# A change to a kernel

A Trainium2 kernel in Tile for eight cores. Each change is traced through the code before it is run; then its result is given, and at the end why.

## The inputs

From the reference program:

~~~python
kernel_name = 'mk_adaln_d1_jaxref_r8_846b46'
_drawn_inputs = setup_float32
def setup_float32(seed: int=0):
    np.random.seed(seed)
    _w = jnp.asarray
    def _L0_attn_setup():
        import jax, jax.numpy as jnp
        import numpy as np
        N_FILTERS = 128
        N_HEADS = 16
        key = jax.random.key(0)
        k1, k2, k3 = jax.random.split(key, 3)
        x = jax.random.normal(k1, (8, 128, N_FILTERS), dtype=jnp.float32)
        w_qkv = jax.random.normal(k2, (N_FILTERS, N_FILTERS * 3), dtype=jnp.float32) * (0.02 / N_FILTERS) ** 0.5
        w_out = jax.random.normal(k3, (N_FILTERS, N_FILTERS), dtype=jnp.float32) * (0.02 / N_FILTERS) ** 0.5
        return {'x': x, 'w_qkv': w_qkv, 'w_out': w_out}
    _L0_attn_in = _L0_attn_setup()
    def _L0_ffn_setup():
        import jax, jax.numpy as jnp
        import numpy as np
        TOP_K = 2
        EPS = 1e-20
        def _moe(x, w_router, w_gate, w_up, w_down):
            B, S, D = x.shape
            E = w_router.shape[1]
            xf = x.reshape(-1, D)
            T = xf.shape[0]
            scores = jax.nn.softmax(xf @ w_router, axis=-1)
            topk_w, topk_idx = jax.lax.top_k(scores, TOP_K)
            topk_w = topk_w / (jnp.sum(topk_w, axis=-1, keepdims=True) + EPS)
            comb = jnp.zeros((T, E), dtype=xf.dtype).at[jnp.arange(T)[:, None], topk_idx].set(topk_w)
            g = jnp.einsum('td,edh->eth', xf, w_gate)
            u = jnp.einsum('td,edh->eth', xf, w_up)
            h = jax.nn.silu(g) * u
            out_e = jnp.einsum('eth,ehd->etd', h, w_down)
            y = jnp.einsum('etd,te->td', out_e, comb)
            return y.reshape(B, S, D)
        key = jax.random.key(0)
        ks = jax.random.split(key, 5)
        B, S, D, E, H = (2, 256, 128, 8, 176)
        sd = 1.0 / np.sqrt(D)
        sh = 1.0 / np.sqrt(H)
        return {'x': jax.random.normal(ks[0], (B, S, D), dtype=jnp.float32), 'w_router': jax.random.normal(ks[1], (D, E), dtype=jnp.float32) * sd, 'w_gate': jax.random.normal(ks[2], (E, D, H), dtype=jnp.float32) * sd, 'w_up': jax.random.normal(ks[3], (E, D, H), dtype=jnp.float32) * sd, 'w_down': jax.random.normal(ks[4], (E, H, D), dtype=jnp.float32) * sh}
    _L0_ffn_in = _L0_ffn_setup()
    _L0_c = _w((lambda *s: np.random.randn(*s).astype(np.float32) * 0.05)(8, 128))
    _L0_wmod = _w((lambda *s: np.random.randn(*s).astype(np.float32) * 0.05)(128, 6 * 128) * 128 ** (-0.5))
    _d = {'L0_attn_x': _L0_attn_in['x'], 'L0_attn_w_qkv': _L0_attn_in['w_qkv'], 'L0_attn_w_out': _L0_attn_in['w_out'], 'L0_ffn_w_router': _L0_ffn_in['w_router'], 'L0_ffn_w_gate': _L0_ffn_in['w_gate'], 'L0_ffn_w_up': _L0_ffn_in['w_up'], 'L0_ffn_w_down': _L0_ffn_in['w_down'], 'L0_c': _L0_c, 'L0_wmod': _L0_wmod}
    _x0 = _d['L0_attn_x']
    _d['L0_attn_x'] = jax.random.normal(jax.random.fold_in(jax.random.key(0), 1), (8, 512, 128), dtype=_x0.dtype)
    del _x0
    return _d
def setup_float32(seed=0):
    import zlib
    import numpy as np
    out = dict(_drawn_inputs(seed))
    spreads = {}
    factors = {'L0_attn_w_qkv': 22.25, 'L0_attn_w_out': 22.821}
    for name, (base, spread) in spreads.items():
        noise = np.random.default_rng([zlib.crc32(name.encode()), seed]).standard_normal(out[name].shape)
        drawn = base * np.exp(spread * noise) if base else spread * noise
        out[name] = jnp.asarray(drawn.astype(out[name].dtype))
    for name, factor in factors.items():
        out[name] = (out[name] * factor).astype(out[name].dtype)
    return out
def setup_inputs():
    return {k: jnp.asarray(v).astype(jnp.bfloat16) for k, v in setup_float32(0).items()}
~~~

## The kernel

This version passes the check below.

~~~python
from contextlib import ExitStack
import concourse.bass as bass
from concourse import mybir
from concourse.kernels.custom_comms.operand import get_peer_info
from concourse.libnrt import PhysicalAddress, logical_to_physical_core_id
F32 = mybir.dt.float32
BF16 = mybir.dt.bfloat16
ACT = mybir.ActivationFunctionType
OP = mybir.AluOpType
PSUM = bass.MemoryType.PSUM
N = 512
D = 128
H = 16
E = 8
HID = 176
NJ = E * HID // 128
EPS = 1e-5
SCALE = 128.0 ** -0.5
LIMIT = (60.0 / SCALE) ** 2
def input_shard_spec():
    mesh = ("core_a", "core_b", "hbm")
    return {"L0_attn_x": (mesh, None, None), "L0_c": (mesh, None)}
def pieces():
    out = []
    for j in range(NJ):
        lo, hi = j * 128, (j + 1) * 128
        for e in range(lo // HID, (hi - 1) // HID + 1):
            a, b = max(lo, e * HID), min(hi, (e + 1) * HID)
            out.append((j, e, a - lo, b - lo, a - e * HID, b - e * HID))
    return out
CHUNKS = ((0, 0, 128), (1, 0, 128), (2, 0, 128), (3, 0, 128))
SHIPS = ((0, 3), (3, 4))
SPRIO = 4
SPREAD = 2
OTHER = {
    100, 104, 121, 158, 174, 175, 225, 232, 235, 236, 237, 244, 272, 288, 294, 295, 296,
}
ORDER = (
    0, 70, 2, 71, 4, 72, 1, 5, 7, 3, 73, 8, 10, 74, 6, 75, 11, 13, 77, 9, 78, 76, 14, 79, 16, 12, 80, 17, 19, 15,
    299, 81, 82, 20, 22, 83, 18, 105, 84, 23, 21, 113, 25, 125, 114, 106, 126, 85, 28, 115, 26, 127, 93, 107, 29,
    128, 24, 108, 94, 129, 109, 31, 130, 87, 131, 110, 34, 132, 116, 32, 133, 101, 27, 111, 95, 134, 35, 102, 300,
    96, 135, 37, 30, 136, 97, 38, 40, 137, 86, 103, 138, 36, 33, 88, 98, 104, 112, 43, 41, 89, 139, 119, 147, 90,
    44, 91, 99, 92, 140, 42, 46, 39, 120, 100, 148, 142, 45, 49, 47, 117, 179, 180, 149, 50, 181, 150, 52, 151,
    182, 118, 141, 183, 48, 163, 53, 55, 121, 155, 143, 184, 185, 51, 164, 152, 122, 58, 54, 56, 186, 156, 187,
    165, 153, 123, 124, 188, 166, 144, 59, 61, 154, 189, 157, 145, 62, 159, 190, 64, 167, 160, 191, 158, 192, 57,
    60, 168, 193, 67, 171, 65, 161, 169, 68, 162, 170, 146, 194, 66, 201, 206, 63, 172, 195, 202, 69, 203, 207,
    211, 239, 240, 204, 208, 196, 212, 241, 242, 205, 216, 209, 243, 197, 217, 210, 252, 245, 173, 213, 218, 244,
    246, 198, 253, 247, 214, 254, 248, 219, 174, 221, 215, 249, 256, 199, 226, 220, 222, 250, 257, 255, 200, 227,
    251, 175, 223, 228, 283, 267, 275, 258, 224, 176, 285, 229, 269, 225, 268, 277, 276, 287, 259, 177, 271, 270,
    231, 178, 230, 260, 261, 278, 279, 262, 232, 272, 233, 284, 273, 274, 280, 282, 281, 234, 263, 286, 235, 264,
    288, 291, 290, 289, 265, 236, 266, 237, 292, 238, 293, 301, 294, 295, 296, 297, 298, 302,
)
class Op:
    def __init__(self, eng, dur, deps, emit, prio, takes=False, shared=False, alt=None):
        self.alt = alt
        self.eng, self.dur, self.deps, self.emit, self.prio, self.takes = eng, dur, deps, emit, prio, takes
        self.shared = shared
        self.start = self.end = None
        self.freed_by = None
def kernel(tc, ins, outs):
    nc = tc.nc
    x_d, c_d = ins["L0_attn_x"], ins["L0_c"]
    out = outs[0]
    with ExitStack() as st:
        cp = st.enter_context(tc.tile_pool(name="const", bufs=1))
        wk = st.enter_context(tc.tile_pool(name="work", bufs=4))
        pp = st.enter_context(tc.tile_pool(name="probs", bufs=3))
        ps_s = st.enter_context(tc.tile_pool(name="ps_s", bufs=2, space=PSUM))
        ps_av = st.enter_context(tc.tile_pool(name="ps_av", bufs=1, space=PSUM))
        ps_m = st.enter_context(tc.tile_pool(name="ps_m", bufs=3, space=PSUM))
        xs = cp.tile([128, 4, D], BF16, name="xs")
        nc.sync.dma_start(out=xs[:], in_=x_d[0].rearrange("(p j) d -> p j d", p=128))
        cT = cp.tile([128, 1], BF16, name="cT")
        nc.scalar.dma_start(out=cT[:], in_=c_d[:, :].rearrange("o k -> k o"))
        wmod = cp.tile([128, 6 * D], BF16, name="wmod")
        nc.scalar.dma_start(out=wmod[:], in_=ins["L0_wmod"][:, :])
        wqkv = cp.tile([128, 3 * D], BF16, name="wqkv")
        nc.sync.dma_start(out=wqkv[:], in_=ins["L0_attn_w_qkv"][:, :])
        wo = cp.tile([128, D], BF16, name="wo")
        nc.sync.dma_start(out=wo[:], in_=ins["L0_attn_w_out"][:, :])
        wr = cp.tile([128, E], BF16, name="wr")
        nc.sync.dma_start(out=wr[:], in_=ins["L0_ffn_w_router"][:, :])
        wg = cp.tile([128, E, HID], BF16, name="wg")
        nc.sync.dma_start(out=wg[:], in_=ins["L0_ffn_w_gate"].rearrange("e d h -> d e h"))
        wu = cp.tile([128, E, HID], BF16, name="wu")
        nc.sync.dma_start(out=wu[:], in_=ins["L0_ffn_w_up"].rearrange("e d h -> d e h"))
        ET = mybir.EngineType
        st.enter_context(tc.manual_schedule(engines={ET.PE, ET.Activation, ET.DVE, ET.Pool}))
        junk = cp.tile([128, 512], BF16, name="junk")
        nc.vector.memset(junk[:], 0.0)
        ident = cp.tile([128, 128], BF16, name="ident")
        nc.gpsimd.memset(ident[:], 1.0)
        nc.gpsimd.affine_select(out=ident[:], in_=ident[:], pattern=[[-1, 128]], compare_op=OP.is_equal,
                                fill=0.0, base=0, channel_multiplier=1)
        nhalf = cp.tile([128, 4], F32, name="nhalf")
        nc.gpsimd.memset(nhalf[:], -0.5)
        mask = cp.tile([128, 8], F32, name="mask")
        nc.gpsimd.memset(mask[:], 1.0)
        nc.gpsimd.affine_select(out=mask[:], in_=mask[:], pattern=[[-8, 8]], compare_op=OP.is_ge,
                                fill=0.0, base=0, channel_multiplier=1)
        nc.gpsimd.affine_select(out=mask[:], in_=mask[:], pattern=[[8, 8]], compare_op=OP.is_ge,
                                fill=0.0, base=7, channel_multiplier=-1)
        ind = cp.tile([128, 8], F32, name="ind")
        nc.gpsimd.memset(ind[:], 1.0)
        nc.gpsimd.affine_select(out=ind[:], in_=ind[:], pattern=[[-1, 8]], compare_op=OP.is_equal,
                                fill=0.0, base=-64, channel_multiplier=1)
        blk = cp.tile([64, 32], BF16, name="blk")
        nc.gpsimd.memset(blk[:], 0.0)
        nc.gpsimd.tensor_copy(out=blk[:, 0:8], in_=mask[0:64, :])
        P = pieces()
        qT = cp.tile([128, 2, N], BF16, name="qT")
        nc.vector.memset(qT[64:128], 0.0)
        kT = cp.tile([128, 2, N], BF16, name="kT")
        nc.vector.memset(kT[64:128], 0.0)
        wd = cp.tile([128, len(P), D], BF16, name="wd")
        vt = cp.tile([128, 4, H, 9], BF16, name="vt")
        tc_ = cp.tile([128, 1], F32, name="tc_")
        nc.scalar.activation(out=tc_[:], in_=cT[:], func=ACT.Tanh, scale=0.5)
        ch = cp.tile([128, 1], F32, name="ch")
        nc.gpsimd.tensor_scalar(out=ch[:], in0=cT[:], scalar1=0.5, scalar2=None, op0=OP.mult)
        s1 = cp.tile([128, 128], BF16, name="s1")
        nc.scalar.activation(out=s1[:], in_=tc_[:].to_broadcast([128, 128]), func=ACT.Identity, scale=ch[:], bias=ch[:])
        warm = ps_s.tile([128, 512], F32, tag="s", name="warm")
        for i in range(7):
            nc.tensor.matmul(warm[:], lhsT=junk[:, 0:128], rhs=junk[:], start=True, stop=True)
        pmod = ps_m.tile([128, 512], F32, tag="m", name="pmod")
        for j in range(6):
            nc.tensor.matmul(pmod[:, j:j + 1], lhsT=wmod[:, j * D:(j + 1) * D], rhs=s1[:, 0:1], start=True, stop=True)
        for i, j in enumerate((2, 5)):
            nc.tensor.matmul(pmod[:, 128 * (i + 1):128 * (i + 2)], lhsT=s1[:], rhs=wmod[:, j * D:(j + 1) * D],
                             start=True, stop=True)
        for i in range(2):
            nc.tensor.matmul(warm[:], lhsT=junk[:, 0:128], rhs=junk[:], start=True, stop=True)
        st1 = cp.tile([128, 4, 6], F32, name="st1")
        mv1 = cp.tile([128, 4, 2], F32, name="mv1")
        ve1 = cp.tile([128, 4], F32, name="ve1")
        rs1 = cp.tile([128, 4], F32, name="rs1")
        for u in range(2):
            for t in (2 * u, 2 * u + 1):
                nc.vector.bn_stats(out=st1[:, t, :], in_=xs[:, t, :])
            for t in (2 * u, 2 * u + 1):
                nc.vector.bn_aggr(out=mv1[:, t, :], in_=st1[:, t, :])
            sl = slice(2 * u, 2 * u + 2)
            nc.vector.tensor_scalar(out=ve1[:, sl], in0=mv1[:, sl, 1], scalar1=EPS, scalar2=None, op0=OP.add)
            nc.gpsimd.tensor_tensor(out=rs1[:, sl], in0=ve1[:, sl], in1=nhalf[:, sl], op=OP.pow)
        xn = cp.tile([128, 4, D], BF16, name="xn1")
        ptr = [ps_m.tile([128, 256], BF16, tag="m", name="ptr") for _ in range(2)]
        modT = cp.tile([128, 6], F32, name="modT")
        m1 = cp.tile([128, 6], F32, name="m1")
        for t in range(4):
            if t == 2:
                nc.vector.tensor_copy(out=modT[:], in_=pmod[:, 0:6])
                nc.vector.tensor_scalar(out=m1[:], in0=modT[:], scalar1=1.0, scalar2=None, op0=OP.add)
            nc.vector.tensor_scalar(out=xn[:, t, :], in0=xs[:, t, :], scalar1=mv1[:, t, 0:1], scalar2=rs1[:, t:t + 1],
                                    op0=OP.subtract, op1=OP.mult)
            nc.tensor.transpose(ptr[t // 2][:, t % 2 * 128:(t % 2 + 1) * 128], xn[:, t, :], ident[:])
            for i in range((0, 2, 0, 3)[t]):
                nc.tensor.matmul(warm[:], lhsT=junk[:, 0:128], rhs=junk[:], start=True, stop=True)
        pm = cp.tile([128, 256], F32, name="pm")
        nc.scalar.copy(out=pm[:], in_=pmod[:, 128:384])
        hT = cp.tile([128, N], BF16, name="hT")
        nc.scalar.activation(out=hT[:, 0:256], in_=ptr[0][:], func=ACT.Identity, scale=m1[:, 1:2],
                             bias=modT[:, 0:1])
        nc.vector.tensor_scalar(out=hT[:, 256:512], in0=ptr[1][:], scalar1=m1[:, 1:2], scalar2=modT[:, 0:1],
                                op0=OP.mult, op1=OP.add)
        km = cp.tile([128, H, N], BF16, name="km")
        def mask_k(h):
            nc.vector.tensor_scalar(out=km[:, h, :], in0=kT[:, h // 8, :], scalar1=mask[:, h % 8:h % 8 + 1],
                                    scalar2=ind[:, h % 8:h % 8 + 1], op0=OP.mult, op1=OP.add)
        def project_qk(base, hf, name):
            t = ps_m.tile([128, 512], F32, tag="m", name=name)
            nc.tensor.matmul(t[0:64, :], lhsT=wqkv[:, base + hf * 64:base + (hf + 1) * 64], rhs=hT[:], start=True, stop=True)
            return t
        pk = project_qk(D, 0, "pk0")
        nc.vector.tensor_copy(out=kT[0:64, 0, :], in_=pk[0:64, :])
        pq = project_qk(0, 0, "pq0")
        nc.scalar.copy(out=qT[0:64, 0, :], in_=pq[0:64, :])
        for h in range(2):
            mask_k(h)
        pv = ps_m.tile([128, 512], F32, tag="m", name="pv")
        for t in range(4):
            nc.tensor.matmul(pv[:, t * 128:(t + 1) * 128], lhsT=hT[:, t * 128:(t + 1) * 128], rhs=wqkv[:, 2 * D:3 * D],
                             start=True, stop=True)
        nc.gpsimd.memset(vt[:, :, :, 8:9], 1.0)
        nc.gpsimd.memset(wd[:], 0.0)
        for i, (j, e, a, b, ha, hb) in enumerate(P):
            nc.sync.dma_start(out=wd[a:b, i, :], in_=ins["L0_ffn_w_down"][e, ha:hb, :])
        nc.scalar.copy(out=vt[:, :, :, 0:8], in_=pv[:].rearrange("p (t h e) -> p t h e", t=4, h=H))
        pk1 = project_qk(D, 1, "pk1")
        pq1 = project_qk(0, 1, "pq1")
        nc.scalar.copy(out=qT[0:64, 1, :], in_=pq1[0:64, :])
        C = 128
        HG = 2
        NG = H // HG
        NC = N // C
        wgf = wg[:].rearrange("p e h -> p (e h)")
        wuf = wu[:].rearrange("p e h -> p (e h)")
        gab = cp.tile([128, 256], F32, name="gab")
        sgn = cp.tile([128, 256], F32, name="sgn")
        wog = cp.tile([128, D], BF16, name="wog")
        gbh = cp.tile([128, 128], F32, name="gbh")
        wdg = cp.tile([128, len(P), D], BF16, name="wdg")
        sg, avs = {}, {}
        bank = ps_av.tile([128, 512], F32, name="bank")
        groups = [(ci, g) for ci, (_, _, n) in enumerate(CHUNKS) for g in range(H * n // 256)]
        def scores(G, s=None):
            ci, g = groups[G]
            tj, p0, n = CHUNKS[ci]
            hg = 256 // n
            if s is None:
                s = ps_s.tile([128, hg, 4, n], F32, tag="s", name="s")
            for i in range(hg):
                h = g * hg + i
                for kb in range(4):
                    nc.tensor.matmul(s[:, i, kb, :], lhsT=km[:, h, kb * 128:(kb + 1) * 128],
                                     rhs=qT[:, h // 8, tj * 128 + p0:tj * 128 + p0 + n], start=True, stop=True)
            sg[G] = s
        def probs(G, p=None):
            n = CHUNKS[groups[G][0]][2]
            p = p or pp.tile([128, 256 // n, 4, n], BF16, tag="p", name="p")
            nc.scalar.activation(out=p[:], in_=sg[G][:], func=ACT.Exp, scale=SCALE)
            sg[G] = p
        def values(G):
            ci, g = groups[G]
            n = CHUNKS[ci][2]
            hg = 256 // n
            if g == 0:
                avs[ci] = bank[0:n, 0:H * 9].rearrange("p (h e) -> p h e", h=H)
            for i in range(hg):
                h = g * hg + i
                for kb in range(4):
                    nc.tensor.matmul(avs[ci][:, h, :], lhsT=sg[G][:, i, kb, :], rhs=vt[:, kb, h, :],
                                     start=(kb == 0), stop=(kb == 3))
        sq = cp.tile([64, 2, 2, N], BF16, name="sq")
        safe = cp.tile([1, 1], mybir.dt.int32, name="safe")
        def square(i, hf):
            src = (qT, kT)[i]
            nc.gpsimd.tensor_tensor(out=sq[:, i, hf, :], in0=src[0:64, hf, :], in1=src[0:64, hf, :], op=OP.mult)
        def gates():
            nc.gpsimd.tensor_scalar(out=sgn[:], in0=pm[:], scalar1=0.0, scalar2=2.0, op0=OP.is_ge, op1=OP.mult)
            nc.gpsimd.tensor_scalar(out=sgn[:], in0=sgn[:], scalar1=-1.0, scalar2=None, op0=OP.add)
            nc.gpsimd.tensor_tensor(out=gab[:], in0=pm[:], in1=sgn[:], op=OP.mult)
            nc.gpsimd.tensor_scalar(out=gab[:], in0=gab[:], scalar1=0.25, scalar2=None, op0=OP.max)
            nc.gpsimd.tensor_tensor(out=gab[:], in0=gab[:], in1=sgn[:], op=OP.mult)
            nc.gpsimd.tensor_tensor(out=wog[:], in0=wo[:], in1=gab[:, 0:128], op=OP.mult)
            nc.gpsimd.tensor_scalar(out=gbh[:], in0=gab[:, 128:256], scalar1=0.5, scalar2=None, op0=OP.mult)
        def opening():
            mask_k(4)
            mask_k(5)
            square(1, 0)
            square(0, 0)
            square(0, 1)
            yield
            mask_k(6)
            mask_k(7)
            nc.vector.tensor_copy(out=kT[0:64, 1, :], in_=pk1[0:64, :])
            square(1, 1)
            yield
            mask_k(8)
            mask_k(9)
            gates()
            yield
            mask_k(10)
            mask_k(11)
            mask_k(12)
            mask_k(13)
            pn = ps_m.tile([128, N], F32, tag="m", name="pn")
            for i in range(2):
                for hf in range(2):
                    r = 32 * (2 * i + hf)
                    nc.tensor.matmul(pn[r:r + 32, :], lhsT=blk[:], rhs=sq[:, i, hf, :], start=True, stop=True)
            nrm = cp.tile([128, 1], BF16, name="nrm")
            nc.vector.tensor_reduce(out=nrm[:], in_=pn[:], axis=mybir.AxisListType.X, op=OP.max)
            yield
            mask_k(14)
            mask_k(15)
            pw = ps_m.tile([1, 128], F32, tag="m", name="pw")
            nc.tensor.matmul(pw[:], lhsT=nrm[:], rhs=ident[:], start=True, stop=True)
            row = cp.tile([1, 128], F32, name="row")
            nc.vector.tensor_copy(out=row[:], in_=pw[:])
            both = cp.tile([1, 64], F32, name="both")
            nc.vector.tensor_tensor(out=both[:], in0=row[:, 0:64], in1=row[:, 64:128], op=OP.mult)
            peak = cp.tile([1, 1], F32, name="peak")
            nc.vector.tensor_reduce(out=peak[:], in_=both[:], axis=mybir.AxisListType.X, op=OP.max)
            nc.vector.tensor_scalar(out=safe[:], in0=peak[:], scalar1=LIMIT, scalar2=None, op0=OP.is_le)
            yield
        neg = cp.tile([128, 2, 4, 128], BF16, name="neg")
        def with_row_max(flag, s1_):
            with tc.If(flag < 1):
                s0 = sg[NG]
                nc.vector.memset(neg[:], 0.0)
                for hf in range(2):
                    with tc.For_i(0, 8, 1) as j:
                        for qb in range(4):
                            full = (s0, s1_)[qb // 2][:].rearrange("p a b c -> p (a b c)")[:, (qb % 2) * N:(qb % 2 + 1) * N]
                            nc.tensor.matmul(full, lhsT=qT[:, hf, qb * 128:(qb + 1) * 128],
                                             rhs=km[:, bass.ds(j + 8 * hf, 1), :].rearrange("p a n -> p (a n)"),
                                             start=True, stop=True)
                            nc.vector.tensor_reduce(out=neg[:, hf, qb, bass.ds(j + 64, 1)], in_=full,
                                                    axis=mybir.AxisListType.X, op=OP.max)
                nc.vector.tensor_scalar(out=neg[:], in0=neg[:], scalar1=-1.0, scalar2=None, op0=OP.mult)
                for hf in range(2):
                    pt = ps_m.tile([128, N], BF16, tag="m", name="pt")
                    for qb in range(4):
                        nc.tensor.transpose(pt[:, qb * 128:(qb + 1) * 128], neg[:, hf, qb, :], ident[:])
                    nc.vector.tensor_copy(out=qT[64:128, hf, :], in_=pt[64:128, :])
                redo = cp.tile([128, HG, 4, C], BF16, name="redo")
                for hf in range(2):
                    with tc.For_i(0, 8 // HG, 1) as g:
                        for i in range(HG):
                            h = g * HG + (8 * hf + i)
                            for kb in range(4):
                                nc.tensor.matmul(
                                    s0[:, i, kb, :],
                                    lhsT=km[:, bass.ds(h, 1), kb * 128:(kb + 1) * 128].rearrange("p a n -> p (a n)"),
                                    rhs=qT[:, hf, 0:C], start=True, stop=True)
                        nc.scalar.activation(out=redo[:], in_=s0[:], func=ACT.Exp, scale=SCALE)
                        for i in range(HG):
                            h = g * HG + (8 * hf + i)
                            for kb in range(4):
                                nc.tensor.matmul(
                                    avs[0][:, bass.ds(h, 1), :].rearrange("p a n -> p (a n)"), lhsT=redo[:, i, kb, :],
                                    rhs=vt[:, kb, bass.ds(h, 1), :].rearrange("p a n -> p (a n)"),
                                    start=(kb == 0), stop=(kb == 3))
                for G in (NG - 2, NG - 1):
                    p = sg[G]
                    scores(G, s1_)
                    probs(G, p)
                scores(NG, s0)
        scores(0)
        mask_k(2)
        mask_k(3)
        scores(1)
        q = opening()
        for G in range(NG):
            probs(G)
            if G == NG - 2:
                flag = nc.values_load(safe[0:1, 0:1], min_val=0, max_val=1)
            next(q, None)
            if G == NG - 2:
                hot = ps_m.tile([128, 512], F32, tag="m", name="hot")
                nc.tensor.matmul(hot[:], lhsT=junk[:, 0:128], rhs=junk[:], start=True, stop=True)
            if G < NG - 1:
                scores(G + 2)
            if G < NG - 2:
                values(G)
        nc.tensor.matmul(hot[:], lhsT=junk[:, 0:128], rhs=junk[:], start=True, stop=True)
        spare = ps_s.tile([128, HG, 4, C], F32, tag="s", name="spare")
        with_row_max(flag, spare)
        values(NG - 2)
        scores(NG + 1, spare)
        values(NG - 1)
        na = sum(n == 128 for _, _, n in CHUNKS)
        recv = cp.tile([128, 8, na, D], BF16, name="recv")
        ysb = cp.tile([128, na, D], BF16, name="ysb")
        recv2 = cp.tile([64, 8, 2, D], BF16, name="recv2")
        ysb2 = cp.tile([64, 2, D], BF16, name="ysb2")
        ops, before, downs = [], {}, []
        def op(eng, dur, deps, emit, prio, takes=False, shared=False, alt=None):
            o = Op(eng, dur, deps, emit, prio, takes, shared, alt)
            ops.append(o)
            return o
        def finish(ci, av_done):
            tj, p0, C = CHUNKS[ci]
            T = {}
            w = C / 128
            def new(pool, shape, dt, name, **kw):
                T[name] = pool.tile(shape, dt, tag=name + str(C), name=name, **kw)
                return T[name]
            chain, late = ci * 0.01, 20 + ci
            prio = chain
            res = xs[:, tj, :]
            po, pa = bank[:, 144:208].bitcast(BF16), bank[0:C, 208:336]
            pt, pr = bank[:, 336:400].bitcast(BF16), bank[0:C, 400:408]
            def e_rl():
                new(wk, [C, H, 1], F32, "rl")
                nc.vector.reciprocal(out=T["rl"][:], in_=avs[ci][:, :, 8:9])
            def e_o():
                new(wk, [C, H, 8], BF16, "o")
                nc.vector.tensor_tensor(out=T["o"][:], in0=avs[ci][:, :, 0:8], in1=T["rl"][:].to_broadcast([C, H, 8]),
                                        op=OP.mult)
            def e_to():
                nc.tensor.transpose(po[:, 0:C], T["o"][:].rearrange("p h e -> p (h e)"), ident[0:C, 0:C])
            last = ci == len(CHUNKS) - 1
            def e_oT(eng):
                new(wk, [128, C], BF16, "oT")
                if eng == "ACT":
                    nc.scalar.copy(out=T["oT"][:], in_=po[:, 0:C])
                else:
                    nc.vector.tensor_copy(out=T["oT"][:], in_=po[:, 0:C])
            def e_pa():
                nc.tensor.matmul(pa, lhsT=ident[0:C, 0:C], rhs=res, start=True, stop=False)
                nc.tensor.matmul(pa, lhsT=T["oT"][:], rhs=wog[:], start=False, stop=True)
            def e_x1(eng):
                new(wk, [C, D], F32, "x1")
                if eng == "ACT":
                    nc.scalar.copy(out=T["x1"][:], in_=pa)
                else:
                    nc.vector.tensor_copy(out=T["x1"][:], in_=pa)
            def e_bn():
                new(wk, [C, 6], F32, "st2")
                nc.vector.bn_stats(out=T["st2"][:], in_=pa)
            def e_ag():
                new(wk, [C, 2], F32, "mv2")
                nc.vector.bn_aggr(out=T["mv2"][:], in_=T["st2"][:])
            def e_ve():
                new(wk, [C, 1], F32, "ve2")
                nc.vector.tensor_scalar(out=T["ve2"][:], in0=T["mv2"][:, 1:2], scalar1=EPS, scalar2=None, op0=OP.add)
            def e_rs():
                new(wk, [C, 1], F32, "rs2")
                nc.gpsimd.tensor_tensor(out=T["rs2"][:], in0=T["ve2"][:], in1=nhalf[0:C, 0:1], op=OP.pow)
            def e_xn():
                new(wk, [C, D], BF16, "xn2")
                nc.vector.tensor_scalar(out=T["xn2"][:], in0=T["x1"][:], scalar1=T["mv2"][:, 0:1], scalar2=T["rs2"][:],
                                        op0=OP.subtract, op1=OP.mult)
            def e_pt():
                nc.tensor.transpose(pt[:, 0:C], T["xn2"][:], ident[0:C, 0:C])
            def e_h2(eng):
                new(wk, [128, C], BF16, "h2")
                if eng == "ACT":
                    nc.scalar.activation(out=T["h2"][:], in_=pt[:, 0:C], func=ACT.Identity, scale=m1[:, 4:5],
                                         bias=modT[:, 3:4])
                    return
                nc.vector.tensor_scalar(out=T["h2"][:], in0=pt[:, 0:C], scalar1=m1[:, 4:5], scalar2=modT[:, 3:4],
                                        op0=OP.mult, op1=OP.add)
            def e_pr():
                nc.tensor.matmul(pr, lhsT=T["h2"][:], rhs=wr[:], start=True, stop=True)
            def e_lg(eng):
                new(wk, [C, E], F32, "lg")
                if eng == "ACT":
                    nc.scalar.copy(out=T["lg"][:], in_=pr)
                else:
                    nc.vector.tensor_copy(out=T["lg"][:], in_=pr)
            def e_top():
                new(wk, [C, 8], F32, "top")
                nc.vector.max(out=T["top"][:], in_=T["lg"][:])
            def e_nm():
                new(wk, [C, 1], F32, "nm")
                nc.vector.reduce_max(out=T["nm"][:], in_=T["lg"][:], axis=mybir.AxisListType.X, negate=True)
            def e_ex():
                new(wk, [C, E], F32, "ex")
                new(wk, [C, 1], F32, "z")
                nc.scalar.activation(out=T["ex"][:], in_=T["lg"][:], func=ACT.Exp, bias=T["nm"][:], accum_out=T["z"][:])
            def e_es():
                new(wk, [C, E], F32, "es")
                new(wk, [C, 1], F32, "s12")
                nc.vector.scalar_tensor_tensor(out=T["es"][:], in0=T["lg"][:], scalar=T["top"][:, 1:2], in1=T["ex"][:],
                                               op0=OP.is_ge, op1=OP.mult, accum_out=T["s12"][:])
            def e_sz():
                new(wk, [C, 1], F32, "sz")
                nc.vector.scalar_tensor_tensor(out=T["sz"][:], in0=T["z"][:], scalar=1e-20, in1=T["s12"][:],
                                               op0=OP.mult, op1=OP.add)
            def e_rc():
                nc.vector.reciprocal(out=T["sz"][:], in_=T["sz"][:])
            def e_cb():
                new(wk, [C, E], F32, "cb")
                nc.vector.tensor_scalar(out=T["cb"][:], in0=T["es"][:], scalar1=T["sz"][:], scalar2=None, op0=OP.mult)
            d = av_done
            freed = dict(before)
            for eng, dur, fn in (("DVE", 0.165, e_rl), ("DVE", 0.2, e_o), ("PE", 0.07, e_to),
                                 ("DVE", 0.135, e_oT), ("PE", 0.14, e_pa)):
                d = op(eng, dur, (d if fn is e_rl else [d]) + freed.get(fn.__name__, []), fn, prio, shared=True,
                       alt=("ACT", 0.16) if fn is e_oT else None)
                if fn is e_oT:
                    before["e_to"] = [d]
            pa_ = d
            waits = [pa_]
            x1 = op("DVE", 0.2, [pa_], e_x1, prio + 0.002, shared=True, alt=("ACT", 0.16))
            for eng, dur, fn in (("DVE", 0.2, e_bn), ("DVE", 0.075, e_ag),
                                 ("DVE", 0.07, e_ve), ("POOL", 0.51, e_rs), ("DVE", 0.32, e_xn), ("PE", 0.07, e_pt),
                                 ("DVE", 0.255, e_h2)):
                d = op(eng, dur, [d] + ([x1] if fn is e_xn else freed.get(fn.__name__, [])), fn, prio, shared=fn not in (e_ag, e_ve, e_rs, e_xn),
                       alt=("ACT", 0.345) if fn is e_h2 else None)
                waits.append(d)
                if fn is e_bn:
                    before["e_pa"] = [x1, d]
                if fn is e_h2:
                    before["e_pt"] = [d]
            h2 = d
            def e_warm():
                if "gB" not in T:
                    T["gA"], T["gB"] = (ps_s.tile([128, B, C], F32, tag="s", name=k) for k in ("gA", "gB"))
                for i in range(4):
                    nc.tensor.matmul(T["gB"][:, i, :], lhsT=junk[:, 0:128], rhs=junk[:, 0:C], start=True, stop=True)
            def e_stay():
                nc.tensor.matmul(bank[:], lhsT=junk[:, 0:128], rhs=junk[:], start=True, stop=True)
            warms = []
            if last:
                warms = [op("PE", 0.264, [d, exped[len(groups) - 1]], e_warm, 50) for d in waits[:6]]
            pr_ = op("PE", 0.03, [h2] + freed.get("e_pr", []), e_pr, prio, shared=True)
            lg = op("DVE", 0.07, [pr_], e_lg, prio, shared=True, alt=("ACT", 0.1))
            before["e_pr"] = [lg]
            nm = op("DVE", 0.075, [lg], e_nm, 0.9)
            top = op("DVE", 0.075, [lg], e_top, 0.91)
            d = op("ACT", 0.245, [nm], e_ex, 0.9)
            cbd = op("DVE", 0.14, [d, top], e_es, 0.9)
            sz = op("DVE", 0.07, [cbd], e_sz, 0.95)
            rinv = op("DVE", 0.075, [sz], e_rc, 0.95)
            cb = op("DVE", 0.133, [rinv], e_cb, 0.95)
            dst = ysb[:, ci, :] if C == 128 else ysb2[:, int(p0 > 0), :]
            cols = 256 // C
            spans = [(j0, min(2 * cols if last else cols, NJ - j0)) for j0 in range(0, NJ, 2 * cols if last else cols)]
            B = 2 * cols if last else cols
            def e_gu(j0, n, which):
                def f():
                    if last:
                        if which == 0 and j0 < 2 * B:
                            T["g", j0] = T["gB" if j0 else "gA"][:]
                        else:
                            T["gu"[which], j0] = ps_m.tile([128, B, C], F32, tag="m", name="gu1")[:]
                    elif which == 0:
                        gu = ps_m.tile([128, 2, B, C], F32, tag="m", name="gu")
                        T["g", j0], T["u", j0] = gu[:, 0], gu[:, 1]
                    for i in range(n):
                        j = j0 + i
                        nc.tensor.matmul(T["gu"[which], j0][:, i, :], lhsT=(wgf, wuf)[which][:, j * 128:(j + 1) * 128],
                                         rhs=T["h2"][:], start=True, stop=True)
                return f
            def e_th(j0, n):
                def f():
                    tg = T["tg", j0] = wk.tile([128, B, C], F32, tag="tg%d" % last, name="tg", bufs=6)
                    nc.scalar.activation(out=tg[:, 0:n], in_=T["g", j0][:, 0:n], func=ACT.Tanh, scale=0.5)
                return f
            def e_hg(j0, n):
                def f():
                    hg = T["hg", j0] = wk.tile([128, B, C], BF16, tag="hg%d" % last, name="hg", bufs=6)
                    nc.vector.scalar_tensor_tensor(out=hg[:, 0:n], in0=T["tg", j0][:, 0:n], scalar=1.0,
                                                   in1=T["g", j0][:, 0:n], op0=OP.add, op1=OP.mult)
                return f
            def e_us(j0, n):
                def f():
                    us = wk.tile([128, B, C], BF16, tag="us%d" % last, name="us", bufs=6)
                    nc.scalar.copy(out=us[:, 0:n], in_=T["u", j0][:, 0:n])
                    T["u", j0] = us[:]
                return f
            def e_hh(j0, n):
                def f(eng):
                    if "hh" not in T:
                        new(wk, [128, NJ, C], BF16, "hh")
                    eng = nc.gpsimd if eng == "POOL" else nc.vector
                    eng.tensor_tensor(out=T["hh"][:, j0:j0 + n], in0=T["hg", j0][:, 0:n], in1=T["u", j0][:, 0:n],
                                      op=OP.mult)
                return f
            hhs, hgs, stays = {}, [], []
            spread = ci == SPREAD
            gw = 0.066 * w
            for j0, n in spans:
                if last:
                    g = op("PE", n * gw, [h2, exped[len(groups) - 1]] + warms, e_gu(j0, n, 0), 3 + j0 * 0.01,
                           takes=j0 >= 2 * B)
                    u = op("PE", n * gw, [h2], e_gu(j0, n, 1), 3.01 + j0 * 0.01, takes=True)
                else:
                    g = u = op("PE", 2 * n * gw, [h2], lambda j0=j0, n=n: (e_gu(j0, n, 0)(), e_gu(j0, n, 1)()), late,
                                takes=True)
                th = op("ACT", 0.05 + n * C / 1200, [g], e_th(j0, n), 1 + j0 * 0.01)
                us = u
                if last or spread:
                    us = op("ACT", 0.05 + n * C / 1200, [u, th], e_us(j0, n), 1.01 + j0 * 0.01)
                hg = op("DVE", 0.07 + n * C / 960, [us if spread else th], e_hg(j0, n), late + j0 * 0.01)
                if spread:
                    hh = op("POOL", 0.1 + n * C / 490, [hg, us], e_hh(j0, n), late - 0.25 + j0 * 0.01,
                            alt=("DVE", 0.07 + n * C / 1900))
                else:
                    hh = op("DVE", 0.07 + n * C / (1900 if last else 960), [hg, us], e_hh(j0, n), late - 0.25 + j0 * 0.01,
                            alt=("POOL", 0.1 + n * C / 490) if last else ("DVE", 0.07 + n * C / 960))
                if last:
                    u.freed_by = us
                    if j0 >= 2 * B:
                        g.freed_by = hg
                    hgs.append(hg)
                    stays += [op("PE", 0.263, [lg, d], e_stay, 50, shared=True) for d in (th, hg)]
                else:
                    g.freed_by = hg if spread else hh
                for j in range(j0, j0 + n):
                    hhs[j] = hh
            def e_py(half):
                def f():
                    pool, tag = (ps_s, "s") if last else (ps_m, "m")
                    py = pool.tile([128, 512], F32, tag=tag, name="py")[:]
                    T["py", half] = py
                    for e in range(4 * half, 4 * half + 4):
                        mine = [i for i, q in enumerate(P) if q[1] == e]
                        for i in mine:
                            nc.tensor.matmul(py[0:C, (e % 4) * D:(e % 4 + 1) * D], lhsT=T["hh"][:, P[i][0], :],
                                             rhs=wdg[:, i, :], start=(i == mine[0]), stop=(i == mine[-1]))
                return f
            def e_prod(half):
                def f(eng):
                    if "prod" not in T:
                        T["prod"] = wk.tile([C, E, D], BF16, tag="prod", name="prod", bufs=4)
                    py = T["py", half][0:C].rearrange("p (e d) -> p e d", e=4)
                    es = slice(4 * half, 4 * half + 4)
                    if eng == "DVE":
                        nc.vector.tensor_tensor(out=T["prod"][:, es, :], in0=py,
                                                in1=T["cb"][:, es].unsqueeze(2).to_broadcast([C, 4, D]), op=OP.mult)
                    else:
                        for i in range(4):
                            e = 4 * half + i
                            nc.scalar.activation(out=T["prod"][:, e, :], in_=py[:, i, :], func=ACT.Copy,
                                                 scale=T["cb"][:, e:e + 1])
                return f
            def e_fold(k):
                def f(eng):
                    t = T["prod"]
                    (nc.gpsimd if eng == "POOL" else nc.vector).tensor_tensor(
                        out=t[:, 0:k, :], in0=t[:, 0:k, :], in1=t[:, k:2 * k, :], op=OP.add)
                return f
            def e_sum(eng):
                if last:
                    new(wk, [C, D], F32, "acc")
                (nc.gpsimd if eng == "POOL" else nc.vector).tensor_tensor(
                    out=T["acc"][:] if last else dst, in0=T["prod"][:, 0, :], in1=T["x1"][:], op=OP.add)
            def e_mix():
                new(wk, [C, D], F32, "odd")
                for e in range(4, 8):
                    src = T["py", 1][0:C, (e - 4) * D:(e - 3) * D]
                    acc = T["odd" if e % 2 else "acc"][:]
                    if e == 5:
                        nc.vector.tensor_scalar(out=acc, in0=src, scalar1=T["cb"][:, 5:6], scalar2=None, op0=OP.mult)
                    else:
                        nc.vector.scalar_tensor_tensor(out=acc, in0=src, scalar=T["cb"][:, e:e + 1], in1=acc,
                                                       op0=OP.mult, op1=OP.add)
            def e_y():
                nc.vector.tensor_tensor(out=dst, in0=T["acc"][:], in1=T["odd"][:], op=OP.add)
            prods = []
            for half in range(2):
                need = list({id(hhs[q[0]]): hhs[q[0]] for q in P if q[1] // 4 == half}.values())
                py = op("PE", 9 * 0.066, need + hgs[half:half + 1] + stays[0:4], e_py(half), late - 0.3, takes=not last)
                if last and half:
                    py.deps += stays + downs[-1:]
                downs.append(py)
                if last and half == 1:
                    break
                d = op("DVE", 0.61, [py, cb], e_prod(half), late - 0.4, alt=("ACT", 1.0))
                py.freed_by = d
                prods.append(d)
            for k in (2, 1) if last else (4, 2, 1):
                d = op("POOL", 0.1 + k * 0.27, [d] + prods, e_fold(k), late - 0.4, alt=("DVE", 0.07 + k * 0.067))
            d = op("POOL", 0.38, [d, x1], e_sum, late - 0.4, alt=("DVE", 0.2))
            if not last:
                return d
            d = op("DVE", 1.05, [py, cb, d], e_mix, late - 0.4)
            py.freed_by = d
            return op("DVE", 0.2, [d], e_y, late - 0.4)
        def e_wdg():
            nc.gpsimd.tensor_tensor(out=wdg[:], in0=wd[:], in1=gbh[:].unsqueeze(1).to_broadcast([128, len(P), D]), op=OP.mult)
        cc = []
        def open_collective():
            nc.gpsimd.memset(recv[:], 0.0)
            if na < 4:
                nc.gpsimd.memset(recv2[:], 0.0)
            cc.append(st.enter_context(tc.collective(replica_groups=[list(range(8))], shared_outs=[recv[:], recv2[:]],
                                                     sems=4)))
        def ship(k, dst, src, first):
            def f():
                sem = cc[0].sems[k]
                for arm in tc.SwitchCoreId([ET.Pool], n=128):
                    rank = arm.logical % 8
                    root = PhysicalAddress.from_phys(
                        logical_to_physical_core_id(arm.logical - rank, arm.node_id_4), node_id=arm.node_id_4)
                    if rank:
                        peer = get_peer_info(arm.pa, root)
                        cc[0].remote_dma(dst[:, rank], src, remote_sem=sem, pid=peer.peer_pid,
                                         routing_id=peer.peer_routing_id, dma_engine_mask=peer.peer_dma_mask)
                    else:
                        if first:
                            cc[0].wait_entry_barrier(synchronizes=[])
                        inc = 0
                        for r in range(1, 8):
                            peer = PhysicalAddress.from_phys(
                                logical_to_physical_core_id(arm.logical + r, arm.node_id_4), node_id=arm.node_id_4)
                            inc += bin(get_peer_info(peer, root).peer_dma_mask).count("1")
                        cc[0].wait_inc(sem, inc, acquire=[dst[:, 1:8]])
            return f
        def store(dst, mine, theirs):
            nc.sync.dma_start(out=dst[:, 0], in_=mine)
            nc.sync.dma_start(out=dst[:, 1:8], in_=theirs)
        full = out[:, :, :].rearrange("r (p j) d -> p r j d", p=128)
        av_done = {}
        scored, exped, valued = {}, {}, {}
        none = Op("ACT", 0, [], None, 0)
        none.end = 0.0
        for G in range(NG, len(groups)):
            ci, g = groups[G]
            n = CHUNKS[ci][2]
            if G >= NG + 2:
                scored[G] = op("PE", 0.53, [exped[G - 2]], lambda G=G: scores(G), SPRIO + G * 0.001)
            deps = [scored[G]] if G in scored else [none]
            if G - 3 in valued:
                deps.append(valued[G - 3])
            exped[G] = op("ACT", 0.904, deps, lambda G=G: probs(G), 10 + G * 0.001)
            valued[G] = op("PE", 0.18 if n == 128 else 0.42, [exped[G]], lambda G=G: values(G), 5 + G * 0.001, shared=True)
            av_done.setdefault(ci, []).append(valued[G])
        av_done[0] = [op("PE", 0.9, [], lambda: None, -1)]
        ys = []
        for ci in range(len(CHUNKS)):
            first_op = len(ops)
            ys.append(finish(ci, av_done[ci]))
            read = ops[first_op + 1]
            for G in range(NG, len(groups)):
                if groups[G][0] == ci + 1:
                    valued[G].deps.append(read)
        pows = [o for o in ops if o.eng == "POOL" and o.prio < 1]
        wdg_op = op("POOL", 4.6, [pows[0]], e_wdg, 1.5)
        for o in downs:
            o.deps.append(wdg_op)
        opened = op("POOL", 4.0, [pows[1], wdg_op], open_collective, 50)
        shipped = [opened]
        for k, (ci, cj) in enumerate(SHIPS):
            if CHUNKS[ci][2] == 128:
                dst, src, mine = recv[:, :, ci:cj, :], ysb[:, ci:cj, :], ysb[:, ci:cj, :]
                o_dst = full[:, :, ci:cj, :]
            else:
                i = int(CHUNKS[ci][1] > 0)
                dst, src, mine = recv2[:, :, i, :], ysb2[:, i, :], ysb2[:, i, :]
                o_dst = full[64 * i:64 * i + 64, :, 3, :]
            def f(k=k, dst=dst, src=src, mine=mine, o_dst=o_dst):
                ship(k, dst, src, k == 0)()
                store(o_dst, mine, dst[:, 1:8])
            shipped.append(op("POOL", 1.2, [shipped[-1], ys[cj - 1]], f, 60))
        for i in ORDER:
            o = ops[i]
            if o.alt:
                o.emit(o.alt[0] if i in OTHER else o.eng)
            else:
                o.emit()
~~~

## The check

Each version is built for the chip and then run in the instruction-level simulator with its race detector on. The run must end, and the outputs must be finite and agree with the reference within bounds. A version can fail by a data race, a semaphore race, a deadlock, NaN or inf, wrong values, a read of memory that it has not written, or a refusal by the build. The simulator fills memory that was never written with NaN and refuses most reads of bytes that still belong to an earlier tile. Tile gives a tile its slot at its first write; tiles of one tag take their slots in the order in which the code first writes them, while other ready work may be reordered; a deadlock over slots is found when the kernel is built. The race detector takes semaphore waits and drains, with what follows from them, as order. Queue order serves between TensorE's matmuls and transposes, except in the row-tile case below; on another engine it does not order a compute instruction's write after an earlier compute instruction's read, whatever the distance. It also counts as data races, when nothing orders them, two engines on one PSUM bank and 32-partition quadrant, reads included; two matmuls from different row tiles of one tiling mode into one bank and quadrant; and two Pool instructions in which different Q7 cores both read or both write the same 16 partitions, the cores being counted from each operand's start partition. A wait on an engine's compute instruction covers its earlier compute instructions. Most reads of SBUF or PSUM bytes last written under another tensor's name are refused, padding included.

## Change 1, to the kernel above

~~~diff
--- before.py
+++ after.py
@@ -29,26 +29,26 @@
             out.append((j, e, a - lo, b - lo, a - e * HID, b - e * HID))
     return out
 CHUNKS = ((0, 0, 128), (1, 0, 128), (2, 0, 128), (3, 0, 128))
-SHIPS = ((0, 3), (3, 4))
+SHIPS = ((0, 2), (2, 4))
 SPRIO = 4
 SPREAD = 2
 OTHER = {
-    100, 104, 121, 158, 174, 175, 225, 232, 235, 236, 237, 244, 272, 288, 294, 295, 296,
+    100, 104, 112, 116, 162, 176, 210, 230, 232, 234, 235, 236, 244, 259, 288, 294, 295,
 }
 ORDER = (
-    0, 70, 2, 71, 4, 72, 1, 5, 7, 3, 73, 8, 10, 74, 6, 75, 11, 13, 77, 9, 78, 76, 14, 79, 16, 12, 80, 17, 19, 15,
-    299, 81, 82, 20, 22, 83, 18, 105, 84, 23, 21, 113, 25, 125, 114, 106, 126, 85, 28, 115, 26, 127, 93, 107, 29,
-    128, 24, 108, 94, 129, 109, 31, 130, 87, 131, 110, 34, 132, 116, 32, 133, 101, 27, 111, 95, 134, 35, 102, 300,
-    96, 135, 37, 30, 136, 97, 38, 40, 137, 86, 103, 138, 36, 33, 88, 98, 104, 112, 43, 41, 89, 139, 119, 147, 90,
-    44, 91, 99, 92, 140, 42, 46, 39, 120, 100, 148, 142, 45, 49, 47, 117, 179, 180, 149, 50, 181, 150, 52, 151,
-    182, 118, 141, 183, 48, 163, 53, 55, 121, 155, 143, 184, 185, 51, 164, 152, 122, 58, 54, 56, 186, 156, 187,
-    165, 153, 123, 124, 188, 166, 144, 59, 61, 154, 189, 157, 145, 62, 159, 190, 64, 167, 160, 191, 158, 192, 57,
-    60, 168, 193, 67, 171, 65, 161, 169, 68, 162, 170, 146, 194, 66, 201, 206, 63, 172, 195, 202, 69, 203, 207,
-    211, 239, 240, 204, 208, 196, 212, 241, 242, 205, 216, 209, 243, 197, 217, 210, 252, 245, 173, 213, 218, 244,
-    246, 198, 253, 247, 214, 254, 248, 219, 174, 221, 215, 249, 256, 199, 226, 220, 222, 250, 257, 255, 200, 227,
-    251, 175, 223, 228, 283, 267, 275, 258, 224, 176, 285, 229, 269, 225, 268, 277, 276, 287, 259, 177, 271, 270,
-    231, 178, 230, 260, 261, 278, 279, 262, 232, 272, 233, 284, 273, 274, 280, 282, 281, 234, 263, 286, 235, 264,
-    288, 291, 290, 289, 265, 236, 266, 237, 292, 238, 293, 301, 294, 295, 296, 297, 298, 302,
+    0, 70, 2, 71, 4, 72, 1, 5, 7, 3, 73, 8, 10, 74, 6, 75, 11, 13, 76, 77, 9, 14, 78, 16, 12, 79, 80, 17, 81, 19,
+    15, 82, 20, 22, 83, 113, 18, 93, 23, 21, 84, 109, 25, 94, 125, 85, 110, 114, 126, 24, 127, 28, 26, 115, 128,
+    111, 95, 116, 129, 29, 31, 27, 96, 131, 112, 101, 32, 34, 97, 102, 132, 130, 35, 133, 87, 37, 33, 30, 105, 98,
+    134, 299, 103, 135, 38, 36, 136, 40, 106, 99, 137, 104, 86, 100, 41, 138, 43, 151, 107, 139, 155, 152, 140,
+    108, 46, 39, 156, 44, 88, 153, 147, 42, 154, 157, 148, 47, 163, 45, 49, 158, 89, 179, 300, 119, 90, 50, 164,
+    91, 180, 92, 149, 181, 48, 52, 182, 150, 120, 141, 183, 53, 142, 51, 55, 117, 165, 185, 184, 56, 58, 54, 186,
+    166, 187, 143, 118, 159, 167, 59, 188, 144, 57, 61, 168, 160, 189, 121, 190, 64, 60, 171, 62, 169, 145, 161,
+    170, 65, 122, 162, 191, 146, 67, 173, 123, 216, 63, 192, 172, 68, 124, 66, 174, 217, 69, 201, 218, 175, 211,
+    239, 193, 202, 240, 219, 241, 203, 212, 242, 194, 204, 195, 243, 221, 213, 196, 245, 252, 205, 226, 222, 246,
+    247, 254, 214, 253, 176, 197, 227, 244, 248, 255, 223, 228, 206, 177, 249, 198, 224, 207, 250, 256, 257, 178,
+    251, 229, 199, 225, 220, 215, 208, 301, 258, 275, 267, 276, 259, 230, 268, 209, 200, 277, 261, 269, 210, 260,
+    279, 281, 283, 278, 273, 271, 270, 262, 285, 282, 233, 280, 274, 272, 284, 263, 234, 287, 291, 264, 286, 231,
+    289, 290, 265, 266, 292, 288, 232, 294, 295, 293, 296, 235, 236, 297, 237, 238, 298, 302,
 )
 class Op:
     def __init__(self, eng, dur, deps, emit, prio, takes=False, shared=False, alt=None):
@@ -467,7 +467,7 @@
             waits = [pa_]
             x1 = op("DVE", 0.2, [pa_], e_x1, prio + 0.002, shared=True, alt=("ACT", 0.16))
             for eng, dur, fn in (("DVE", 0.2, e_bn), ("DVE", 0.075, e_ag),
-                                 ("DVE", 0.07, e_ve), ("POOL", 0.51, e_rs), ("DVE", 0.32, e_xn), ("PE", 0.07, e_pt),
+                                 ("DVE", 0.07, e_ve), ("POOL", 0.51, e_rs), ("DVE", 0.26, e_xn), ("PE", 0.07, e_pt),
                                  ("DVE", 0.255, e_h2)):
                 d = op(eng, dur, [d] + ([x1] if fn is e_xn else freed.get(fn.__name__, [])), fn, prio, shared=fn not in (e_ag, e_ve, e_rs, e_xn),
                        alt=("ACT", 0.345) if fn is e_h2 else None)
@@ -717,7 +717,7 @@
             def f(k=k, dst=dst, src=src, mine=mine, o_dst=o_dst):
                 ship(k, dst, src, k == 0)()
                 store(o_dst, mine, dst[:, 1:8])
-            shipped.append(op("POOL", 1.2, [shipped[-1], ys[cj - 1]], f, 60))
+            shipped.append(op("POOL", 1.2, [shipped[-1]] + ys[ci:cj], f, 60))
         for i in ORDER:
             o = ops[i]
             if o.alt:
~~~

### Trace

**Step 1. The hunks.**
- `SHIPS` becomes `((0, 2), (2, 4))`. This alters the slices of `recv`, `ysb` and `full` moved under `sems[0]` and `sems[1]`.
- `OTHER` is replaced, so some ops emit on their `alt` engine.
- `ORDER` is replaced, which moves emission against the tags "s" (2 slots), "m" (3), "p" (3), the `tg/hg/us` tags (6) and the PSUM tile `bank`.
- The `e_xn` duration goes from 0.32 to 0.26.
- The deps of a ship become `[shipped[-1]] + ys[ci:cj]`.

**Step 2. The numbering.** Groups 8..31 give ops 0..69: G=8 is 0,1, G=9 is 2,3, and from G=10 scores/probs/values are 4+3k, 5+3k, 6+3k. Op 70 is the empty one. `finish` starts at 71, 125, 179 and 239. After those come 299 (`e_wdg`), 300 (collective), 301 and 302 (ships). Both deps and the duration only fill Op fields; the printed emission loop is `for i in ORDER`. What matters is therefore whether ORDER itself writes before it reads and frees before it allocates.

**Step 3. Attention slots.** Does a `scores` allocate "s" before the probs two groups earlier?
- First: `0, 70, 2, 71, 4` puts 4 after 0, and 7 follows 2.
- Middle: 43 (G=23) needs 38, and 46 needs 41; both are earlier.
- Last: 64 needs 59, and 67 needs 62; the list reads `62, 169, ... 65, ... 67`.

For "p", probs G needs values G-3. Op 8 follows 1, 35 follows 27, 62 follows 54 (`58, 54, 186 ... 62`) and 68 follows 60. Each values op follows its probs, ending `68, 124, 66, 174, 217, 69`. Both tags close.

**Step 4. `bank`.** `avs` columns 0:144 are rewritten by the next chunk's values ops, beginning with its first. The list has `72, 1`, then `126, 24`, then `180, 92, 149, 181, 48`, so each `e_o` read precedes the rewrite. Each `e_rl` (125, 179, 239) follows the chunk's last values op (21, 45, 69).

`po` pairs are 73/74, 127/128, 181/182 and 241/242, in order. `pa` of chunk 1 (129) is read by 131 and 130 before 183; 183 is read by 185 and 184 before 243. The pairs `pt` 190/191 and `pr` 192/193 precede 250 and 258. `e_stay` overwrites the whole bank: its first emission is 281, after 244 and 259, the last readers.

The Trainium skill's PSUM page says a second `first_mm` in one bank and quadrant clears the bits of an open group. Each accumulating group here (`e_pa`, each head in `values`) is issued inside one emit with no other matmul between, so no open group is cut.

**Step 5. Tag "m", three slots.** A chunk 0 or 1 tile is freed at hh, a chunk 2 gate tile at hg, a `py` at prod.
- 113, 93, 109 fill three; 116, 96, 112 free them before 101.
- 101, 97, 105 fill three; 104 and 100 free two; 151 and 155 make three with 105; 108 frees 105 before 147; 154 frees 151 before 163; 158 frees 155 before 119.
- 150 and 120 free 147 and 119 before 117. Then 159, 167, 171 are three, and 170 and 162 free two before 173 and 216.
- 172 and 174 free before 201 and 211; 219 and 204 free before 221 and 226; 214 frees 211 before 206.
- 224 and 229 leave only 206. Then 276 and 268 make three; 209 frees 206 before 283; 278 and 270 free before 233 and 284; 234 and 287 free before 231.

The count never passes three.

**Step 6. The last chunk's "s" tiles.** 252 creates `gA` and `gB` and writes `gB`; probs 65 and 68 are already emitted. All six warms (252..257) precede 275, which overwrites `gB`; 267 writes `gA`. 291 needs a slot: `gB` readers 277 and 279 and `gA` readers 269 and 271 come before it, and both slots are then free for 291 and 293.

**Step 7. Reads before writes in the MoE part.** Expert half 0 uses j 0..5, half 1 uses j 5..10.
- Chunk 0: 119 needs 104, 108, 112, 116; 117 needs 96, 100, 104. All earlier.
- Chunk 1: 171 needs 150, 154, 158; 173 needs also 162, 166, 170: `170, 65, 122, 162, 191, 146, 67, 173`.
- Chunk 2: 233 needs 215, 220, 225, 230; 231 needs 205, 210, 215. All earlier.
- Chunk 3: 291 needs 272 and 280; 293 needs 280 and 288.

Prods follow `cb`: 92 before 120, 146 before 172, 200 before 234, 266 before 292. Folds 121, 175, 235 follow both prods, though half 1 is sometimes first; `if "prod" not in T` covers that. 296 precedes 297, which accumulates into `acc`. 299 precedes 119. In chunk 2 at most four or five `hg0`/`us0` tiles live at once, below six.

**Step 8. Engines.** Several ids (100, 104, 112, 116, 162) have a DVE alternative to DVE and change nothing. 259 and 244 go to ScalarE, which reads PSUM legally. 232 and 234 go to ScalarE with `cb` as a per-partition scale. 296 stays on Pool: `prod` and `x1` are SBUF tiles, so the PSUM page's ban on GpSimd is respected. 288 on Pool reads `hg` and `us`, both SBUF.

**Step 9. The ships.** Is `ysb[:, 0:2]` complete at 301? 124 and 178 are earlier in ORDER. At 302, 238 and 298 are earlier. `recv[:, :, 0:2]` and `[:, :, 2:4]` are disjoint, and each ship has its own semaphore through `sems[k]`; `inc` depends on masks, not size. The two stores cover j 0..3 of `full` once.

On rank 0, Pool now waits inside 301 with Pool ops 288, 296, 237, 238 behind it. Could that be a cycle? The peers' first ship needs their own 124 and 178, with no result of rank 0's later Pool ops. 300 precedes 301 on each core. The internals of `collective` are not printed, but its calls and the first-ship barrier are unchanged.

**Step 10. Weighing.** No read precedes its write, no slot count is exceeded, and the shipped slices are finished. The riskiest new access is the early transfer of `ysb[:, 0:2]` with Pool work queued behind it; `178` standing ahead of `301` in ORDER, and the per-ship `sem = cc[0].sems[k]`, close it. The forecast is a pass, with residual doubt about the unprinted collective code.

Verdict before the run: it passes the check (chance of passing: 88 in 100).

### Result

The version passed the check.

## Why change 1 passed

A near version read memory that it had not written, or went out of bounds:

~~~text
concourse.bass_interp.WorkerFailure: Worker process crashed during simulation: 4 (exit code 1), 5 (exit code 1), 6 (exit code 1), 7 (exit code 1)
Worker 4 raised RuntimeError: Attempt to read data for sbuf tensor ysb_638 (id: 59) accessed memory that's partially uninitialized
(The other workers' errors are in this exception's `raised`, and on stderr.)
~~~

From that version to this one (the hunks that bear on the fault; one other is left out):

~~~diff
--- before.py
+++ after.py
@@ -34,20 +34,20 @@
 SPREAD = 2
 OTHER = {
-    108, 112, 116, 154, 230, 232, 234, 235, 236, 237, 244, 280, 288, 294, 295, 296,
+    100, 104, 112, 116, 162, 176, 210, 230, 232, 234, 235, 236, 244, 259, 288, 294, 295,
 }
 ORDER = (
-    0, 70, 2, 71, 4, 72, 1, 5, 7, 73, 3, 8, 74, 10, 75, 6, 11, 76, 77, 13, 9, 14, 78, 16, 12, 79, 80, 17, 299, 81,
-    19, 15, 82, 20, 22, 83, 18, 101, 23, 21, 25, 109, 102, 125, 126, 84, 26, 127, 28, 103, 110, 128, 104, 129, 97,
-    29, 130, 131, 85, 105, 31, 24, 106, 98, 132, 133, 111, 86, 87, 134, 34, 27, 30, 32, 107, 112, 300, 135, 108,
-    99, 35, 88, 93, 136, 37, 94, 137, 100, 38, 40, 113, 36, 33, 138, 151, 95, 114, 96, 41, 139, 43, 117, 152, 141,
-    115, 140, 89, 116, 44, 142, 90, 163, 39, 91, 46, 42, 92, 153, 164, 154, 118, 49, 45, 47, 119, 165, 147, 50,
-    166, 179, 52, 180, 120, 148, 48, 181, 155, 55, 53, 121, 182, 51, 149, 156, 183, 159, 150, 56, 185, 184, 167,
-    58, 54, 122, 160, 168, 186, 157, 187, 143, 59, 57, 61, 158, 188, 123, 161, 169, 171, 62, 162, 189, 170, 144,
-    124, 64, 190, 60, 65, 145, 191, 67, 146, 192, 173, 221, 172, 68, 193, 63, 66, 174, 222, 69, 201, 223, 175, 226,
-    239, 202, 240, 224, 194, 241, 203, 242, 196, 227, 204, 243, 206, 176, 245, 211, 228, 207, 246, 253, 177, 212,
-    244, 247, 229, 195, 248, 255, 178, 205, 216, 254, 252, 213, 208, 197, 249, 214, 198, 217, 250, 257, 256, 218,
-    251, 215, 225, 219, 199, 209, 275, 267, 258, 277, 269, 259, 276, 210, 268, 260, 261, 279, 281, 284, 278, 262,
-    271, 273, 270, 282, 280, 283, 220, 263, 230, 274, 285, 272, 231, 264, 287, 286, 265, 291, 288, 290, 289, 301,
-    266, 200, 292, 232, 293, 233, 294, 295, 296, 297, 234, 298, 302, 235, 236, 237, 238,
+    0, 70, 2, 71, 4, 72, 1, 5, 7, 3, 73, 8, 10, 74, 6, 75, 11, 13, 76, 77, 9, 14, 78, 16, 12, 79, 80, 17, 81, 19,
+    15, 82, 20, 22, 83, 113, 18, 93, 23, 21, 84, 109, 25, 94, 125, 85, 110, 114, 126, 24, 127, 28, 26, 115, 128,
+    111, 95, 116, 129, 29, 31, 27, 96, 131, 112, 101, 32, 34, 97, 102, 132, 130, 35, 133, 87, 37, 33, 30, 105, 98,
+    134, 299, 103, 135, 38, 36, 136, 40, 106, 99, 137, 104, 86, 100, 41, 138, 43, 151, 107, 139, 155, 152, 140,
+    108, 46, 39, 156, 44, 88, 153, 147, 42, 154, 157, 148, 47, 163, 45, 49, 158, 89, 179, 300, 119, 90, 50, 164,
+    91, 180, 92, 149, 181, 48, 52, 182, 150, 120, 141, 183, 53, 142, 51, 55, 117, 165, 185, 184, 56, 58, 54, 186,
+    166, 187, 143, 118, 159, 167, 59, 188, 144, 57, 61, 168, 160, 189, 121, 190, 64, 60, 171, 62, 169, 145, 161,
+    170, 65, 122, 162, 191, 146, 67, 173, 123, 216, 63, 192, 172, 68, 124, 66, 174, 217, 69, 201, 218, 175, 211,
+    239, 193, 202, 240, 219, 241, 203, 212, 242, 194, 204, 195, 243, 221, 213, 196, 245, 252, 205, 226, 222, 246,
+    247, 254, 214, 253, 176, 197, 227, 244, 248, 255, 223, 228, 206, 177, 249, 198, 224, 207, 250, 256, 257, 178,
+    251, 229, 199, 225, 220, 215, 208, 301, 258, 275, 267, 276, 259, 230, 268, 209, 200, 277, 261, 269, 210, 260,
+    279, 281, 283, 278, 273, 271, 270, 262, 285, 282, 233, 280, 274, 272, 284, 263, 234, 287, 291, 264, 286, 231,
+    289, 290, 265, 266, 292, 288, 232, 294, 295, 293, 296, 235, 236, 297, 237, 238, 298, 302,
 )
 class Op:
@@ -718,5 +718,5 @@
                 ship(k, dst, src, k == 0)()
                 store(o_dst, mine, dst[:, 1:8])
-            shipped.append(op("POOL", 1.2, [shipped[-1], ys[cj - 1]], f, 60))
+            shipped.append(op("POOL", 1.2, [shipped[-1]] + ys[ci:cj], f, 60))
         for i in ORDER:
             o = ops[i]
~~~

The change moves the split, so the second ship now sends `ysb[:, 2:4]`, which two chunks write: op 238 writes chunk 2's part through `e_sum`, op 298 writes chunk 3's through `e_y`. The easiest break is a ship emitted before one of those writes. The printed loop `for i in ORDER` takes no notice of `deps`. Tile takes its dependencies from the order of emission, so a read emitted before the write gets no wait for it.

The new `ORDER` ends `237, 238, 298, 302` and has `124` and `178` ahead of `301`, so each ship's slice is complete when it is emitted. The `deps` line, `[shipped[-1]] + ys[ci:cj]`, states the same requirement for whatever produced `ORDER`.

The near version has `[shipped[-1], ys[cj - 1]]`, which for `(2, 4)` names only chunk 3, and its `ORDER` ends `298, 302, 235, 236, 237, 238`. Op 302 there reads `ysb[:, 2]` before 238 has written it. The message agrees: `ysb_638` is "partially uninitialized". It does not say whether the remote send or the local `store` read first; either is likely. The rule, no read of unwritten bytes, is the message's. The original kernel was protected by `(3, 4)`, a one-chunk second ship, and by `124`, `178` and `238` all standing ahead of `301`.

On a chip. No chip run of this version is shown, and a pass in the simulator leaves that open.

The trace in hindsight. The forecast was right. Step 9 decided it: "At 302, 238 and 298 are earlier" is the fact the near version lacks. Step 10 names the less exposed ship, though `178` ahead of `301` also holds in the near version.

Step 9's "Pool now waits inside 301" does not hold for the arrival count: as called, `wait_inc` executes nothing and holds no engine. Later accesses to `dst[:, 1:8]`, here the `store`, wait for the count. Whether `wait_entry_barrier` holds Pool is not printed, so the deadlock question rested partly on left-out code.

Step 8 is false in "296 stays on Pool": the kernel above lists 296 in `OTHER`, so `e_sum` ran there on its alternative, DVE, and the change moves it to Pool. Its operands `prod`, `x1` and `acc` are SBUF tiles, so the move is still legal. Step 4 leaves out 251, which reads `pt` from `bank` after 244; it too stands before 281.

Recounted and right: the op numbering, the three-slot "m" walk, the "s" and "p" pairs, and the hh needs of each `py`. The pass settles the doubt about the unprinted collective code for the simulator only.

To carry over. When a fixed emission order is regenerated after a transfer is widened to several producers' slices, check that every producer's writing op, not just the last chunk's, stands before the transfer in that order.
